# Shared expert down-projection weight preparation moved from the opening steps into the first unit's steps, on one PSUM bank

A Trainium2 kernel in raw Bass, reviewed for correctness before it was run.

## The reference

~~~python
import numpy as np
import jax
import jax.numpy as jnp
def _softmax(x, axis=-1):
    return jax.nn.softmax(x, axis=axis)
def _gelu(x):
    return jax.nn.gelu(x, approximate=True)
def _silu(x):
    return jax.nn.silu(x)
def _sigmoid(x):
    return jax.nn.sigmoid(x)
def _layernorm(x, axis=-1, eps=1e-05):
    m = jnp.mean(x, axis=axis, keepdims=True)
    v = jnp.var(x, axis=axis, keepdims=True)
    return (x - m) / jnp.sqrt(v + eps)
def _scatter_add(tgt, idx, src, axis=0):
    return tgt.at[idx].add(src)
def _segment_sum(src, seg, n):
    return jax.ops.segment_sum(src, seg, n)
kernel_name = 'mk_flamingo_gated_d1_seqx_r4_f1eb8e'
def setup_inputs(seed: int=0):
    np.random.seed(seed)
    _w = jnp.asarray
    def _rec_inputs():
        import jax
        import jax.numpy as jnp
        _rk = jax.random.key(seed)
        x = -0.0002928 + 1 * jax.random.normal(jax.random.fold_in(_rk, 1), (4, 1024, 256), jnp.float32)
        _lenS = 1024 - jax.random.randint(jax.random.fold_in(_rk, 7), (4,), 0, max(1, 1024 // 4) + 1, jnp.int32)
        _lenS2 = 77 - jax.random.randint(jax.random.fold_in(_rk, 8), (4,), 0, max(1, 77 // 4) + 1, jnp.int32)
        _ctx_1024P = jax.random.normal(jax.random.fold_in(_rk, 11), (4, 16, 256), jnp.float32)
        _ctx_1024c = jax.random.dirichlet(jax.random.fold_in(_rk, 511), 0.3 * jnp.ones((16,), jnp.float32), (4, 77))
        _ctx_1024t = jnp.einsum('bsk,bkd->bsd', _ctx_1024c, _ctx_1024P)
        _ctx_1024t = _ctx_1024t * jax.lax.rsqrt(jnp.mean(jnp.square(_ctx_1024t)) + 1e-12) * 0.953939
        ctx_1024 = -1.39393e-06 + 0.999914 * (_ctx_1024t + 0.3 * jax.random.normal(jax.random.fold_in(_rk, 611), (4, 77, 256), jnp.float32))
        _validS = jnp.arange(1024)[None, :] < _lenS[:, None]
        _validS2 = jnp.arange(77)[None, :] < _lenS2[:, None]
        _causal = jnp.tril(jnp.ones((1024, 1024), dtype=bool))
        mask_Bx1xSxS2_if1 = jnp.where(jnp.ones((4, 1, 1024, 77), dtype=bool), 1, 0).astype(jnp.int32)
        _g = jax.random.normal(jax.random.fold_in(_rk, 9001), (2, 1), jnp.float32)
        _g = jnp.sign(_g) * jnp.maximum(jnp.abs(_g), 1.0) + (_g == 0) * 1.0
        g_xattn = _g[0]
        g_ffn = _g[1]
        return (x, ctx_1024, mask_Bx1xSxS2_if1, g_xattn, g_ffn)
    x, ctx_1024, mask_Bx1xSxS2_if1, g_xattn, g_ffn = _rec_inputs()
    def _L0_xattn_setup():
        import jax, jax.numpy as jnp
        import numpy as np
        HIDDEN = 256
        N_HEAD = 16
        D_HEAD = HIDDEN // N_HEAD
        key = jax.random.key(seed)
        ks = jax.random.split(key, 12)
        B, S, H = (2, 512, HIDDEN)
        scale = 1.0 / np.sqrt(H)
        inp = {'q': jax.random.normal(ks[0], (B, S, H), jnp.float32), 'k': jax.random.normal(ks[1], (B, S, H), jnp.float32), 'v': jax.random.normal(ks[2], (B, S, H), jnp.float32), 'mask': jnp.ones((B, 1, S, S), jnp.int32), 'w_q': jax.random.normal(ks[3], (H, H), jnp.float32) * scale, 'b_q': jnp.zeros((H,), jnp.float32), 'w_k': jax.random.normal(ks[4], (H, H), jnp.float32) * scale, 'b_k': jnp.zeros((H,), jnp.float32), 'w_v': jax.random.normal(ks[5], (H, H), jnp.float32) * scale, 'b_v': jnp.zeros((H,), jnp.float32), 'w_o': jax.random.normal(ks[6], (H, H), jnp.float32) * scale, 'b_o': jnp.zeros((H,), jnp.float32)}
        return inp
    _L0_xattn_all = _L0_xattn_setup()
    _L0_xattn_in = {k: v for k, v in _L0_xattn_all.items() if k in ('w_q', 'b_q', 'w_k', 'b_k', 'w_v', 'b_v', 'w_o', 'b_o')}
    del _L0_xattn_all
    def _L0_ffn_setup():
        import jax, jax.numpy as jnp
        import numpy as np
        B, S, H, I, E, K = (4, 512, 256, 688, 4, 2)
        key = jax.random.key(seed)
        ks = jax.random.split(key, 8)
        inv_h = 1.0 / np.sqrt(H)
        inv_i = 1.0 / np.sqrt(I)
        return {'x': jax.random.normal(ks[0], (B, S, H), jnp.float32), 'gate_w': jax.random.normal(ks[1], (E, H), jnp.float32) * inv_h, 'eg': jax.random.normal(ks[2], (E, I, H), jnp.float32) * inv_h, 'eu': jax.random.normal(ks[3], (E, I, H), jnp.float32) * inv_h, 'ed': jax.random.normal(ks[4], (E, H, I), jnp.float32) * inv_i, 'sg': jax.random.normal(ks[5], (I, H), jnp.float32) * inv_h, 'su': jax.random.normal(ks[6], (I, H), jnp.float32) * inv_h, 'sd': jax.random.normal(ks[7], (H, I), jnp.float32) * inv_i}
    _L0_ffn_all = _L0_ffn_setup()
    _L0_ffn_in = {k: v for k, v in _L0_ffn_all.items() if k in ('gate_w', 'eg', 'eu', 'ed', 'sg', 'su', 'sd')}
    del _L0_ffn_all
    return {'x': x, 'ctx_1024': ctx_1024, 'mask_Bx1xSxS2_if1': mask_Bx1xSxS2_if1, 'g_xattn': g_xattn, 'g_ffn': g_ffn, 'L0_xattn_w_q': _L0_xattn_in['w_q'], 'L0_xattn_b_q': _L0_xattn_in['b_q'], 'L0_xattn_w_k': _L0_xattn_in['w_k'], 'L0_xattn_b_k': _L0_xattn_in['b_k'], 'L0_xattn_w_v': _L0_xattn_in['w_v'], 'L0_xattn_b_v': _L0_xattn_in['b_v'], 'L0_xattn_w_o': _L0_xattn_in['w_o'], 'L0_xattn_b_o': _L0_xattn_in['b_o'], 'L0_ffn_gate_w': _L0_ffn_in['gate_w'], 'L0_ffn_eg': _L0_ffn_in['eg'], 'L0_ffn_eu': _L0_ffn_in['eu'], 'L0_ffn_ed': _L0_ffn_in['ed'], 'L0_ffn_sg': _L0_ffn_in['sg'], 'L0_ffn_su': _L0_ffn_in['su'], 'L0_ffn_sd': _L0_ffn_in['sd']}
def reference(x, ctx_1024, mask_Bx1xSxS2_if1, g_xattn, g_ffn, L0_xattn_w_q, L0_xattn_b_q, L0_xattn_w_k, L0_xattn_b_k, L0_xattn_w_v, L0_xattn_b_v, L0_xattn_w_o, L0_xattn_b_o, L0_ffn_gate_w, L0_ffn_eg, L0_ffn_eu, L0_ffn_ed, L0_ffn_sg, L0_ffn_su, L0_ffn_sd):
    import jax
    import jax.numpy as jnp
    def _L0_xattn_ref(q, k, v, mask, w_q, b_q, w_k, b_k, w_v, b_v, w_o, b_o):
        import jax, jax.numpy as jnp
        import numpy as np
        HIDDEN = 256
        N_HEAD = 16
        D_HEAD = HIDDEN // N_HEAD
        B, Sq, H = q.shape
        Sk = k.shape[1]
        qh = (q @ w_q + b_q).reshape(B, Sq, N_HEAD, D_HEAD).transpose(0, 2, 1, 3)
        kh = (k @ w_k + b_k).reshape(B, Sk, N_HEAD, D_HEAD).transpose(0, 2, 1, 3)
        vh = (v @ w_v + b_v).reshape(B, Sk, N_HEAD, D_HEAD).transpose(0, 2, 1, 3)
        scores = jnp.einsum('bhqd,bhkd->bhqk', qh, kh) * D_HEAD ** (-0.5)
        scores = jnp.where(mask == 0, jnp.float32(-10000.0), scores)
        attn = jax.nn.softmax(scores, axis=-1)
        out = jnp.einsum('bhqk,bhkd->bhqd', attn, vh)
        out = out.transpose(0, 2, 1, 3).reshape(B, Sq, H)
        return out @ w_o + b_o
    def _L0_ffn_ref(x, gate_w, eg, eu, ed, sg, su, sd):
        import jax, jax.numpy as jnp
        import numpy as np
        B, S, H, I, E, K = (4, 512, 256, 688, 4, 2)
        xf = x.reshape(-1, x.shape[-1])
        scores = jax.nn.softmax(xf @ gate_w.T, axis=-1)
        topk_w, topk_idx = jax.lax.top_k(scores, K)
        topk_w = topk_w / (topk_w.sum(axis=-1, keepdims=True) + 1e-20)
        comb = jnp.sum(jax.nn.one_hot(topk_idx, E, dtype=x.dtype) * topk_w[..., None], axis=1)
        g = jax.nn.silu(jnp.einsum('nh,eih->eni', xf, eg))
        u = jnp.einsum('nh,eih->eni', xf, eu)
        y_exp = jnp.einsum('eni,ehi->enh', g * u, ed)
        y = jnp.einsum('enh,ne->nh', y_exp, comb)
        y = y + jax.nn.silu(xf @ sg.T) * (xf @ su.T) @ sd.T
        return y.reshape(x.shape)
    x = x + jnp.tanh(g_xattn[0]) * _L0_xattn_ref(_layernorm(x, axis=-1), ctx_1024, ctx_1024, mask_Bx1xSxS2_if1, L0_xattn_w_q, L0_xattn_b_q, L0_xattn_w_k, L0_xattn_b_k, L0_xattn_w_v, L0_xattn_b_v, L0_xattn_w_o, L0_xattn_b_o)
    x = x + jnp.tanh(g_ffn[0]) * _L0_ffn_ref(_layernorm(x, axis=-1), L0_ffn_gate_w, L0_ffn_eg, L0_ffn_eu, L0_ffn_ed, L0_ffn_sg, L0_ffn_su, L0_ffn_sd)
    return x
_drawn_inputs = setup_inputs
def setup_inputs(seed=0):
    import zlib
    import numpy as np
    out = dict(_drawn_inputs(seed))
    spreads = {'L0_xattn_b_q': (0.0, 0.1),
     'L0_xattn_b_k': (0.0, 0.1),
     'L0_xattn_b_v': (0.0, 0.1),
     'L0_xattn_b_o': (0.0, 0.1)}
    factors = {}
    for name, (base, spread) in spreads.items():
        noise = np.random.default_rng([zlib.crc32(name.encode()), seed]).standard_normal(out[name].shape)
        drawn = base * np.exp(spread * noise) if base else spread * noise
        out[name] = jnp.asarray(drawn.astype(out[name].dtype))
    for name, factor in factors.items():
        out[name] = (out[name] * factor).astype(out[name].dtype)
    return out
~~~

## The kernel before

This version passed the check below.

Parts that the change does not touch are left out, as marked.

~~~python
import concourse.bass as bass
from concourse import mybir
from contextlib import ExitStack
fp32 = mybir.dt.float32
f32r = mybir.dt.float32r
i32 = mybir.dt.int32
u8 = mybir.dt.uint8
ALU = mybir.AluOpType
ACT = mybir.ActivationFunctionType
AX = mybir.AxisListType
P = 128
B, S, H = 4, 1024, 256
SK = 77
NH, DH = 16, 16
N = B * S
NT = N // P
UT = 2
NU = NT // UT
UB = NU // B
KC = H // P
HH = NH // 2
HW = HH * SK
CH = 5
PW = CH * P
E = 4
EPS = 1e-5
CG = 32
GW_AT = 480
WARM = 20
TOPK = 2
FF = 688
FC = -(-FF // P)
FH = FF // 2
GU_CUTS = ((0, 512), (512, 1024), (1024, 2 * FF))
GUB = len(GU_CUTS)
FT = FF - (FC - 1) * P
LO_AT = P // 2
NS = (N * TOPK + E * (P - 1)) // P
BT = 4
WIDE = BT * P
NB = (N * TOPK - E * (WIDE - 1) + WIDE - 1) // WIDE
AFTER = NB * BT
SM = NS - AFTER
NX = NB + SM
CUT = FF - P // 2
TURN = 32
SIDES = P // TURN
ON_PE = 2
PASSES = ((0, 0), (0, 1), (1, 0))
XR = 6
NE = N * TOPK // P
EG = 8
NSP = NS + 1
LAST_UP = (FC - 1) * P + LO_AT
SGU = LAST_UP + FT
FIRST = 4
LATE = (NU + 2 - FIRST) // 2
SILU = LATE + 1
# ... lines 59 to 83 left out
def flamingo(nc, x, ctx_in, mask, g_x, g_f, w_q, b_q, w_k, b_k, w_v, b_v, w_o, b_o,
             gate_w, eg, eu, ed, sg, su, sd, out):
    xf = x.rearrange("b s h -> (b s) h")
    xn_d = nc.dram_tensor("xn_scratch", (N + P, H), fp32, kind="Internal").ap()
    xt_d = nc.dram_tensor("xt_scratch", (NU, P, KC * UT * P), fp32, kind="Internal").ap()
    x1_d = nc.dram_tensor("x1_scratch", (NU, P, UT * H), fp32, kind="Internal").ap()
    GU1, WD1 = KC * 2 * FF * 4, FC * H * 4
    GAP = KC * 2 * SGU * 4 - GU1 + 32
    GAP -= GAP % 32
    AT = [SB0, SB0 + E * GU1 + GAP]
    AT += [AT[1] + E * GU1 + GAP]
    AT += [AT[2] + E * WD1]
    REST = AT[3] + E * WD1
# ... lines 97 to 118 left out
def small_tiles(nc, v, sem, place, banks, s_add):
# ... lines 120 to 223 left out
    def on_vector(dve, last_results):
# ... lines 225 to 231 left out
        def step(j, k):
# ... lines 233 to 235 left out
            full = (FC - 1) * P
            nc.vector.tensor_tensor(hid[:, 0:full], p_gu[:, FF:FF + full], sil[:, 0:full], ALU.mult).then_inc(s_hid, 1)
            twice = [P, 2, FF - CUT]
            nc.vector.tensor_tensor(hid[:, full:FC * P].rearrange("p (b i) -> p b i", b=2),
# ... lines 240 to 271 left out
    def on_tensor(pe):
# ... lines 273 to 295 left out
        def hidden_T(j, second_bank=None):
            pe.wait_ge(s_hid, j + 1)
            wait(pe, s_hlo, j)
            for c in range(FC):
# ... lines 300 to 362 left out
def big_tiles(nc, v, m, place, banks):
# ... lines 364 to 445 left out
    def on_scalar(act):
# ... lines 447 to 466 left out
        def silu(n):
            c = n % FC
            act.wait_ge(s_gu, chunks_done(n + 1))
            if n >= 2:
                act.wait_ge(s_hid, chunks_done(n - 1))
            r = height(c)
            act.activation(sil[n % 2][0:r, :], p_gu[c % 2][0][0:r, :], ACT.Silu).then_inc(s_sil, 1)
        def h_hi(n):
            act.wait_ge(s_hid, chunks_done(n + 1))
            r = height(n % FC)
            act.activation(hT[n % 3][0][0:r, :], hid[n % 2][0:r, :], ACT.Copy).then_inc(s_hhi, 1)
        return hold, x_hi, weights_hi, silu, h_hi
    def on_vector(dve):
# ... lines 480 to 498 left out
        def weights_lo(n):
# ... lines 500 to 502 left out
            e = dve.snap(held[j % 2], min_val=0, max_val=E - 1)
            nc.vector.tensor_copy(copied(wst[n % 3][1], c), of_expert(1, e, c)).then_inc(s_wlo, 1)
        def inner(n):
            c = n % FC
            r = height(c)
            up = p_gu[c % 2][1][0:r, :] if c < FC - 1 else p_gu[c % 2][0][r:2 * r, :]
            dve.wait_ge(s_sil, chunks_done(n + 1))
            nc.vector.tensor_tensor(hid[n % 2][0:r, :], up, sil[n % 2][0:r, :], ALU.mult).then_inc(s_hid, 1)
        def h_lo(n):
            j, c = divmod(n, FC)
# ... lines 513 to 529 left out
    def on_tensor(pe):
# ... lines 531 to 541 left out
        def gate_up(j, c):
# ... lines 543 to 545 left out
            pe.wait_ge(s_whi, weights_done(n + 1))
            pe.wait_ge(s_wlo, weights_done(n + 1))
            if n >= 2:
                pe.wait_ge(s_hid, chunks_done(n - 1))
            r = height(c)
            for half in range(2 if c < FC - 1 else 1):
# ... lines 552 to 580 left out
def attend_share_route(nc, v):
# ... lines 582 to 589 left out
    with st:
        def ps(name, shape, dt=fp32):
            return st.enter_context(nc.psum_tensor(name, shape, dt))
        def sem(name):
            return st.enter_context(nc.semaphore(name))
# ... lines 595 to 725 left out
        (s_bst1, s_mv1, s_ve1, s_pw1, s_rs1, s_xh, s_xb, s_xT, s_xTc, s_q, s_qhi, s_qlo, s_blind, s_S, s_cp, s_max,
         s_exp, s_rec, s_P, s_T, s_Tc, s_PV, s_oT, s_Wo, s_x1, s_bst2, s_mv2, s_ve2, s_pw2, s_rs2, s_xn, s_xnT,
         s_xnc, s_xnhi, s_xnlo, s_lg, s_lgc, s_F, s_th, s_ah, s_hid, s_hhi, s_hlo, s_hlast, s_D, s_y, s_wtr, s_whi,
         s_wlo) = (sem("m" + n) for n in (
             "s_bst1 s_mv1 s_ve1 s_pw1 s_rs1 s_xh s_xb s_xT s_xTc s_q s_qhi s_qlo s_blind s_S s_cp s_max "
             "s_exp s_rec s_P s_T s_Tc s_PV s_oT s_Wo s_x1 s_bst2 s_mv2 s_ve2 s_pw2 s_rs2 s_xn s_xnT "
             "s_xnc s_xnhi s_xnlo s_lg s_lgc s_F s_th s_ah s_hid s_hhi s_hlo s_hlast s_D s_y s_wtr s_whi "
             "s_wlo").split())
        s_turn = sem("s_turn_dve")
        s_etr, s_ehi, s_elo = sem("s_etr"), sem("s_ehi"), sem("s_elo")
# ... lines 736 to 741 left out
        late = small_tiles(nc, v, sem, {"ring": ring, "x1in": (x1in_home, xns_home), "raw": (raw_home, tail_home),
                                        "spare": rest.sb},
                           (p_s[:, 0:GUB, :].rearrange("p b n -> p (b n)"), p_m, (p_s[:, 3, :], p_f[0]), p_t), s_add)
        big = big_tiles(nc, v, {"s_rows": s_rows, "s_placed": s_placed, "s_flip": s_flip, "s_xT": s_xnT, "s_xhi": s_xnhi, "s_xlo": s_xnlo, "s_whi": s_whi,
                                "s_wlo": s_wlo, "s_gu": s_F, "s_sil": s_th, "s_hid": s_hid, "s_hhi": s_hhi,
                                "s_hlo": s_hlo, "s_last": s_hlast, "s_y": s_D, "s_yo": s_y, "s_add": s_add,
                                "s_turn": s_turn, "weights": 11},
                        {"ring": ring, "raw": (raw_home, tail_home), "th": (th_home, yout_home),
                         "yout": (yout_home, xin_home), "xns": (xns_home, raw_home), "xin": (xin_home, x1in_home)},
                        ((p_m, p_t), ((p_s[:, 0, :], p_s[:, 1, :]), (p_s[:, 2, :], p_s[:, 3, :])), p_f))
        block = st.enter_context(nc.Block())
        VPIECES = sum(1 for _ in value_pieces())
        GU = [(k, c0, cn) for k in range(KC) for c0, cn in ((0, 4), (4, 2))]
        DN = [(0, c0, 2) for c0 in range(0, FC, 2)]
        groups = {"g": GU, "u": GU, "d": DN}
        PER = sum(len(groups[m]) for m in "gud")
        PIECES = NE // EG
# ... lines 759 to 763 left out
        def cols(ap, n=UT):
            return ap.rearrange("p (c t) -> p c t", c=n)
        wide_f = [p_f[0], p_s[:, 2, :], p_s[:, 3, :], p_f[1]]
        def four_banks(n, c):
            return n >= LATE or (n == LATE - 1 and c >= 2)
        def f_bank(n, c):
            use = 7 * n + c + (c >= 2)
            return wide_f[use % 4] if four_banks(n, c) else p_f[use % 2]
        def d_bank(n):
            use = 7 * (n + 1) + 2
            return wide_f[use % 4] if n + 1 >= LATE else p_f[use % 2]
        def t_bank(n, g):
            return p_s[:, 0, :] if n == NU - 1 and g % 2 else p_t[:, :]
        def e_bank(G):
            if G >= DOWN3:
                return (p_m, p_t)[(G - DOWN3) % 2]
            if G == DOWN3 - 1:
                return p_f[1]
            if G >= LAST3:
                return (p_s[:, 0, :], p_s[:, 1, :], p_t, p_f[0], p_s[:, 2, :])[(G - LAST3) % 5]
            return p_s[:, G % 2, :]
        def w_group(w):
            if w < 8:
                kind, k, part = "gu"[w // 4], w // 2 % 2, w % 2
                return kind, k, 4 * part, 4 - 2 * part
            return "d", 0, 2 * (w - 8), 2
        def w_pieces(w, k, j, c0, cn, bank):
            whole = min(cn, FC - 1 - c0) * P
            if c0 + cn < FC:
                yield w[:, k, j * SGU + c0 * P:j * SGU + c0 * P + whole], bank[:, 0:whole]
            elif j == 0:
                yield w[:, k, c0 * P:FF], bank[:, 0:FF - c0 * P]
            else:
                yield w[:, k, SGU + c0 * P:SGU + c0 * P + whole], bank[:, 0:whole]
                yield w[:, k, LAST_UP:LAST_UP + FT], bank[:, whole:whole + FT]
        def e_group(G):
            e, r = divmod(G, PER)
            if r < 2 * len(GU):
                return e, "gu"[r // len(GU)], *GU[r % len(GU)]
            return e, "d", *DN[r - 2 * len(GU)]
        def matrix_of(G):
            e, r = divmod(G, PER)
            return 3 * e + (r // len(GU) if r < 2 * len(GU) else 2)
        def groups_before(q):
            return q // 3 * PER + q % 3 * len(GU)
        def raw_count(q):
            return sum((16 if i % 3 == 2 else 32) for i in range(q + 1) if i % 2 == q % 2)
        def e_part(G, s):
# ... lines 812 to 818 left out
            return ewgu[s][:, e * KC + k, o + c0 * P:o + c0 * P + w], bank[:, 0:w]
        LAST3 = PER * (E - 1)
        DOWN3 = LAST3 + 2 * len(GU)
        AFTER_UNIT = {2: 8, 3: 10, 4: 10, 5: 11, 6: 12, 7: 13, 8: 15, 9: 15, 10: 15, 11: 16}
# ... lines 823 to 825 left out
        def _(sp):
# ... lines 827 to 865 left out
            def expert_matrix(q):
                if q < 2:
                    sp.wait_ge(s_wtr, PER)
                else:
                    sp.wait_ge(s_etr, groups_before(q - 1))
# ... lines 871 to 891 left out
            def step(i):
                if i + 3 >= XR and has(i + 3):
                    load_x(i + 3)
                if i >= 1 and has(i + 2):
                    load_mask(i + 2)
                if i == 2:
                    sp.wait_ge(s_z, 1)
                    sp.dma_start(v["xn_d"][N:N + P, :], zeros[:, :]).then_inc(s_init, 16)
                    sp.dma_start(out[N:N + P, :], zeros[:, :]).then_inc(s_init, 16)
                n = (i - FIRST) // 2
                odd = (i - FIRST) % 2
                if i == FIRST:
                    load_rows(1)
                    expert_matrix(0)
                    expert_matrix(1)
                if i > FIRST and not odd:
                    load_rows(n + 1)
                if has(i - 2):
                    store_x1(i - 2)
                    store_xn(i - 2)
                if i > FIRST and not odd:
                    store_y(n - 1)
                    load_x1(n + 1)
                if has(i - 2):
                    store_xnT(i - 2)
                if i == 1:
                    sp.wait_ge(s_wtr, 4)
                    sp.dma_start(raw[0][:, 0:KC * FF].rearrange("p (c i) -> p c i", i=FF),
                                 v["sd"].rearrange("(c p) i -> p c i", p=P)).then_inc(s_sraw["d"], 16)
                if i == FIRST - 2:
                    load_rows(0)
                    load_x1(0)
                if i == FIRST - 1:
                    load_x1(1)
                if i > 0 and (i - 1) // UB + 1 < B:
# ... lines 927 to 948 left out
            place = big["sync"](sp)
            sp.wait_ge(s_etr, PER * E)
            sp.wait_ge(s_tail, 2 * E + 2)
            for j in range(ON_PE, NB):
# ... lines 953 to 958 left out
        def _(pool):
# ... lines 960 to 1034 left out
            def tails(e):
                q = 3 * e + 2
                pool.wait_ge(s_raw[q % 2], raw_count(q))
                if e == 0:
                    pool.wait_ge(s_wtr, PER)
                else:
                    pool.wait_ge(s_etr, PER * e)
                src = raw[q % 2][:, 0:KC * FF].rearrange("p (c i) -> p c i", i=FF)[:, :, CUT:FF]
                pool.tensor_copy(tail[:, :, 0:LO_AT], src).then_inc(s_tail, 1)
# ... lines 1044 to 1291 left out
        def _(act):
# ... lines 1293 to 1341 left out
            def gate(n, c):
                act.wait_ge(s_F, FC * n + c + 1)
                wait(act, s_hid, FC * n + c - 3)
                r = P if c < FC - 1 else FT
                share, bank = th[0:r, (FC * n + c) % 4, :], f_bank(n, c)[0:r, 0:UT * P]
                if n < SILU:
                    act.activation(share, bank, ACT.Tanh, scale=0.5).then_inc(s_th, 1)
                else:
                    act.activation(share, bank, ACT.Silu).then_inc(s_th, 1)
            def h_hi(n, c):
                act.wait_ge(s_hid, FC * n + c + 1)
                wait(act, s_D, n)
                if n == 0:
                    act.wait_ge(s_wpad, 4)
                r = P if c < FC - 1 else FT
                act.activation(hT[0][0:r, c, :], hid[0:r, c, :], ACT.Copy).then_inc(s_hhi, 1)
            def w_hi(w):
                kind, k, c0, cn = w_group(w)
                act.wait_ge(s_wtr, w + 1)
                bank = p_f[w % 2]
                if kind == "d":
                    last = act.activation(swd[0][:, c0:c0 + cn, :], bank[:, :].rearrange("p (c h) -> p c h", h=H),
                                          ACT.Copy)
                else:
                    for dst, src in w_pieces(swgu[0], k, "gu".index(kind), c0, cn, bank):
                        last = act.activation(dst, src, ACT.Copy)
                last.then_inc(s_whi, 1)
            def e_hi(G):
                kind = e_group(G)[1]
                act.wait_ge(s_etr, G + 1)
                if G == 0:
                    act.wait_ge(s_Wo, NU)
                    act.wait_ge(s_xb, NU)
                if G == 2 * PER:
                    act.wait_ge(s_spread, PIECES)
                    for k in range(2):
# ... lines 1378 to 1403 left out
            def first_steps():
# ... lines 1405 to 1408 left out
                q_hi(1)
                w_hi(0)
                exps(0, 2)
                w_hi(1)
                w_hi(2)
                exps(0, 3)
                t_copy(0, 0)
                w_hi(3)
                xT_copy(2)
                exps(1, 0)
                t_copy(0, 1)
                w_hi(4)
                q_hi(2)
                t_copy(0, 2)
# ... lines 1423 to 1425 left out
                exps(1, 2, 0, HH // 2)
                w_hi(5)
                exps(1, 2, HH // 2)
                exps(1, 3)
                w_hi(6)
                exps(2, 0)
                t_copy(1, 0)
                exps(2, 1, 0, HH // 2)
                xT_copy(3)
                t_copy(1, 1)
                w_hi(7)
                exps(2, 1, HH // 2)
                q_hi(3)
                t_copy(1, 2)
                t_copy(1, 3)
                w_hi(8)
                xn_copy(0)
                exps(2, 2)
                exps(2, 3)
                lg_copy(0)
                exps(3, 0, 0, HH // 2)
                t_copy(2, 0)
                w_hi(9)
                exps(3, 0, HH // 2)
                t_copy(2, 1)
                xT_copy(4)
                exps(3, 1, 0, HH // 2)
                t_copy(2, 2)
                exps(3, 1, HH // 2)
                q_hi(4)
                t_copy(2, 3)
                w_hi(10)
                xn_hi(0)
                xn_copy(1)
                exps(3, 2)
                exps(3, 3)
            def even_step(i):
                n = (i - FIRST) // 2
                gate(n, 0)
                if n > 0:
                    h_hi(n - 1, 3)
                if has(i - 3):
                    lg_copy(i - 3)
                if n > 0:
# ... lines 1470 to 1477 left out
                    xT_copy(i + 1)
                if has(i):
                    exps(i, 0, HH // 2)
                gate(n, 1)
                if has(i - 1):
                    t_copy(i - 1, 1)
                if has(i):
                    exps(i, 1, 0, HH // 2)
                if has(i + 1):
                    q_hi(i + 1)
                if has(i - 1):
                    t_copy(i - 1, 2)
                if has(i):
                    exps(i, 1, HH // 2)
                if has(i - 1):
                    t_copy(i - 1, 3)
                if has(i + 2):
                    normed(i + 2)
                if has(i - 2):
                    xn_copy(i - 2)
                if has(i):
                    exps(i, 2)
                    exps(i, 3)
                xn_hi(n + 1)
            def odd_step(i):
                n = (i - FIRST) // 2
                if has(i - 3):
                    lg_copy(i - 3)
                h_hi(n, 0)
                h_hi(n, 1)
                if has(i - 1):
                    t_copy(i - 1, 0)
                if has(i):
                    exps(i, 0)
                gate(n, 2)
                if has(i - 1):
                    t_copy(i - 1, 1)
                if has(i + 1):
                    xT_copy(i + 1)
                gate(n, 3)
                if has(i - 1):
                    t_copy(i - 1, 2)
                h_hi(n, 2)
                if has(i + 1):
                    q_hi(i + 1)
# ... lines 1523 to 1538 left out
            first_steps()
            for i in range(FIRST, NU + 2, 2):
                even_step(i)
                odd_step(i + 1)
# ... lines 1543 to 1755 left out
        def _(dve):
# ... lines 1757 to 1833 left out
            def inner(n, c):
# ... lines 1835 to 1845 left out
                if c < FC - 1:
                    wait(dve, s_hlo, (FC - 1) * (n - 1) + c + 1)
                nc.vector.tensor_tensor(hid[0:r, c, :], up, half_gate, ALU.mult).then_inc(s_hid, 1)
            def last_lo(n):
                dve.wait_ge(s_hhi, FC * (n + 1))
                nc.vector.tensor_tensor(hT[0][LO_AT:LO_AT + FT, FC - 1, :], hid[0:FT, FC - 1, :],
                                        hT[0][0:FT, FC - 1, :], ALU.subtract).then_inc(s_hlast, 1)
            def result(n):
                dve.wait_ge(s_D, n + 1)
                dve.wait_ge(s_x1in[n % 2], 16 * (n // 2 + 1))
                wait(dve, s_out[n % 2], 16 * (n // 2))
                if n == 0:
                    dve.wait_ge(s_init, 32)
                nc.vector.scalar_tensor_tensor(out=yout[:, n % 2, :, :], in0=cols(d_bank(n)[:, :]),
                                               scalar=(tgfh if n < SILU else tgf)[:, :], in1=x1in[:, n % 2, :, :], op0=ALU.mult,
                                               op1=ALU.add).then_inc(s_y, 1)
            def w_lo(w):
                kind, k, c0, cn = w_group(w)
                dve.wait_ge(s_whi, w + 1)
                bank = p_f[w % 2]
                if kind == "d":
                    last = nc.vector.tensor_tensor(swd[1][:, c0:c0 + cn, :], bank[:, :].rearrange("p (c h) -> p c h", h=H),
                                                   swd[0][:, c0:c0 + cn, :], ALU.subtract)
                else:
                    j = "gu".index(kind)
                    for (dst, src), (hi, _) in zip(w_pieces(swgu[1], k, j, c0, cn, bank),
                                                   w_pieces(swgu[0], k, j, c0, cn, bank)):
                        last = nc.vector.tensor_tensor(dst, src, hi, ALU.subtract)
                last.then_inc(s_wlo, 1)
            def e_lo(G):
                dve.wait_ge(s_ehi, G + 1)
                dst, src = e_part(G, 1)
# ... lines 1878 to 1902 left out
            for k in range(KC):
                nc.vector.tensor_copy(ctxT[:, k, SK:B * SK], p_f[k][:, 0:(B - 1) * SK]).then_inc(s_ctxT, 1)
            dve.wait_ge(s_bias, 48)
            dve.wait_ge(s_kps, 1)
# ... lines 1907 to 1914 left out
            def context_values(k):
                dve.wait_ge(s_vps, k + 1)
                nc.vector.tensor_tensor(vall[:, 2 * k:2 * k + 2, :], cols(p_f[k][0:SK, :]),
                                        bv[:, :].unsqueeze(1).broadcast_to([SK, 2, H]), ALU.add).then_inc(s_vall, 1)
            def rest_of_start():
# ... lines 1920 to 1928 left out
            def first_steps():
# ... lines 1930 to 1939 left out
                recip(0, 1)
                w_lo(0)
                half_max(0, 3)
                w_lo(1)
                recip(0, 2)
                w_lo(2)
                keys_lo(1, B, 1)
                half_max(1, 0)
                recip(0, 3)
                no_sight(2)
                w_lo(3)
                half_max(1, 1)
                recip(1, 0)
                stats_1(3)
                half_max(1, 2)
                w_lo(4)
                last_t_copy(0)
                q_lo(2)
                half_max(1, 3)
                recip(1, 1)
                recip(1, 2)
                w_lo(5)
                attention_out(0)
                half_max(2, 0)
                recip(1, 3)
                half_max(2, 1)
                attended(0)
                no_sight(3)
                stats_2(0)
                half_max(2, 2)
                normed_2(0)
                recip(2, 0)
                w_lo(6)
                q_lo(3)
                stats_1(4)
                recip(2, 1)
                last_t_copy(1)
                w_lo(7)
                w_lo(8)
                half_max(2, 3)
                recip(2, 2)
                attention_out(1)
                half_max(3, 0)
                recip(2, 3)
                attended(1)
                stats_2(1)
                half_max(3, 1)
                stats_1(5)
                half_max(3, 2)
                recip(3, 0)
                normed_2(1)
                q_lo(4)
                w_lo(9)
                last_t_copy(2)
                w_lo(10)
                recip(3, 1)
                half_max(3, 3)
                no_sight(4)
                recip(3, 2)
            def even_step(i):
                n = (i - FIRST) // 2
                if has(i - 2):
                    attention_out(i - 2)
                if has(i):
                    half_max(i, 0)
                if has(i + 2):
                    stats_1(i + 2)
# ... lines 2007 to 2013 left out
                if n > 0:
                    last_lo(n - 1)
                inner(n, 0)
                if has(i):
                    recip(i, 0)
                if has(i - 2):
                    normed_2(i - 2)
                if has(i + 1):
                    no_sight(i + 1)
                inner(n, 1)
                if has(i + 1):
                    q_lo(i + 1)
                if has(i):
                    half_max(i, 2)
                if has(i - 1):
                    last_t_copy(i - 1)
                if has(i):
                    half_max(i, 3)
                    recip(i, 1)
                    recip(i, 2)
                if n > 0:
                    result(n - 1)
            def odd_step(i):
                n = (i - FIRST) // 2
                if has(i + 2):
                    stats_1(i + 2)
                if has(i - 2):
                    attention_out(i - 2)
                if has(i - 1):
                    recip(i - 1, 3)
                if has(i):
                    half_max(i, 0)
                    half_max(i, 1)
                if has(i - 2):
                    attended(i - 2)
                    stats_2(i - 2)
                inner(n, 2)
                if has(i):
                    recip(i, 0)
                if has(i + 1):
                    no_sight(i + 1)
                inner(n, 3)
                if has(i - 2):
                    normed_2(i - 2)
                if has(i + 1):
# ... lines 2059 to 2070 left out
            first_steps()
            for i in range(FIRST, NU + 2, 2):
                even_step(i)
                odd_step(i + 1)
# ... lines 2075 to 2387 left out
        def _(pe):
# ... lines 2389 to 2497 left out
                    for k in range(KC):
                        for q, (w, x) in enumerate(PASSES):
                            last = nc.tensor.matmul(bank[:, j * UT * P:(j + 1) * UT * P],
                                                    swgu[w][:, k, j * SGU + c * P:j * SGU + (c + 1) * P],
                                                    xns[x][:, n % 2, k, :],
                                                    start=(k == 0 and q == 0), stop=(k == KC - 1 and q == 2))
                if part != 0:
                    last.then_inc(s_F, 1)
            def gate_up_waits(n, c):
                if c == 0:
                    pe.wait_ge(s_xnlo, n + 1)
                    if n == 0:
                        pe.wait_ge(s_wlo, PER)
                        pe.wait_ge(s_wpad, 4)
                if four_banks(n, c):
                    if n == LATE - 1 and c == 2:
                        pe.wait_ge(s_exp, 4 * NU)
                    if c < FC - 1:
                        pe.wait_ge(s_hid, FC * n + c - (3 if c < 2 else 2))
                    else:
                        pe.wait_ge(s_y, n)
                elif c == 0:
                    wait(pe, s_hid, FC * (n - 1) + 5)
                elif c == 3:
                    wait(pe, s_y, n)
                    pe.wait_ge(s_hid, FC * n + 2)
                elif c == 1:
                    wait(pe, s_hid, FC * n)
                else:
                    pe.wait_ge(s_hid, FC * n + c - (c != 2))
            def down(n, part=None):
                if part != 1:
                    pe.wait_ge(s_hlo, (FC - 1) * (n + 1))
                    pe.wait_ge(s_hlast, n + 1)
                    if n < LATE - 1:
                        pe.wait_ge(s_hid, FC * (n + 1) + 1)
                    elif n < NU - 1:
                        pe.wait_ge(s_hid, FC * (n + 1) - 1)
                    else:
                        pe.wait_ge(s_hid, FC * NU)
                bank = d_bank(n)
                for t in range(UT) if part is None else (part,):
                    at = slice(t * P, (t + 1) * P)
                    for c in range(FC - 1):
                        for q, (x, w) in enumerate(PASSES):
                            nc.tensor.matmul(bank[:, t * H:(t + 1) * H], hT[x][:, c, at], swd[w][:, c, :],
                                             start=(c == 0 and q == 0), stop=False)
                    for w in range(2):
                        last = nc.tensor.matmul(bank[:, t * H:(t + 1) * H], hT[0][:, FC - 1, at], swd[w][:, FC - 1, :],
                                                start=False, stop=(w == 1))
                if part != 0:
                    last.then_inc(s_D, 1)
            def w_T(w):
                kind, k, c0, cn = w_group(w)
                if w < 2:
                    pe.wait_ge(s_vall, 2)
                else:
                    pe.wait_ge(s_wlo, w - 1)
                bank = p_f[w % 2]
                src_raw = raw["gud".index(kind) % 2]
                pe.wait_ge(s_sraw[kind], 16 if kind == "d" else 32)
                if kind == "d":
                    if c0 + cn == FC:
                        pe.wait_ge(s_tail, 2)
                    for c in range(c0, c0 + cn):
                        for kk in range(KC):
                            src = tail[:, kk, :] if c == FC - 1 else src_raw[:, kk * FF + c * P:kk * FF + (c + 1) * P]
                            last = nc.tensor.transpose(bank[:, (c - c0) * H + kk * P:(c - c0) * H + (kk + 1) * P],
                                                       src, ident[:, :])
                else:
                    for c in range(c0, c0 + cn):
# ... lines 2569 to 2572 left out
            def e_T(G):
                e, kind, k, c0, cn = e_group(G)
                q = matrix_of(G)
                if G < 2:
                    pe.wait_ge(s_p, 1)
                elif G < LAST3:
                    pe.wait_ge(s_elo, G - 1)
                elif G < LAST3 + 5:
                    pe.wait_ge(s_elo, LAST3)
                    pe.wait_ge(s_hid, FC * (NU - 1) + 4)
                elif G < LAST3 + 2 * len(GU):
                    pe.wait_ge(s_elo, G - 4)
                elif G == DOWN3 + 2:
                    pe.wait_ge(s_elo, DOWN3 + 1)
                bank = e_bank(G)
# ... lines 2588 to 2610 left out
            for k in range(KC):
                for b in range(1, B):
                    last = nc.tensor.transpose(p_f[k][:, (b - 1) * SK:b * SK], ctx_sb[:, b, k * P:(k + 1) * P],
                                               ident[0:SK, 0:SK])
            last.then_inc(s_ctxps, 1)
# ... lines 2616 to 2637 left out
            def values_of_context(half):
                if half == 0:
                    pe.wait_ge(s_wv, 16)
                for b in range(2 * half, 2 * half + 2):
                    for k in range(KC):
                        last = nc.tensor.matmul(p_f[half][0:SK, b % 2 * H:(b % 2 + 1) * H],
                                                ctxT[:, k, b * SK:(b + 1) * SK], wv[:, k, :],
                                                start=(k == 0), stop=(k == KC - 1))
                last.then_inc(s_vps, 1)
            def first_steps():
# ... lines 2648 to 2653 left out
                q_T(1)
                w_T(0)
                scores(0, 3)
                w_T(1)
                w_T(2)
                scores(1, 0)
                w_T(3)
                prob_T(0, 0)
                x_T(2)
                scores(1, 1)
                w_T(4)
                prob_T(0, 1)
                q_T(2)
# ... lines 2667 to 2669 left out
                prob_T(0, 4)
                w_T(5)
                scores(1, 3)
                prob_v(0)
                scores(2, 0)
                w_T(6)
                prob_T(1, 0)
                scores(2, 1)
                out_proj(0)
                w_T(7)
                x_T(3)
                scores(2, 2)
                prob_T(1, 1)
                q_T(3)
                prob_T(1, 2)
                prob_T(1, 3)
                w_T(8)
                xn_T(0)
                prob_T(1, 4)
                scores(2, 3)
                logits(0)
                prob_v(1)
                scores(3, 0)
                w_T(9)
                out_proj(1)
                prob_T(2, 0)
                scores(3, 1)
                x_T(4)
                prob_T(2, 1)
                w_T(10)
                scores(3, 2)
                prob_T(2, 2)
                q_T(4)
                prob_T(2, 3)
                scores(3, 3)
                prob_T(2, 4)
                xn_T(1)
                logits(1)
                prob_v(2)
            def even_step(i):
                n = (i - FIRST) // 2
                if has(i):
                    scores(i, 0)
# ... lines 2713 to 2718 left out
                    prob_T(i - 1, 0)
                if has(i + 1):
                    x_T(i + 1)
                gate_up(n, 1)
                if has(i - 1):
                    prob_T(i - 1, 1)
                if has(i + 1):
                    q_T(i + 1)
                if has(i - 1):
                    prob_T(i - 1, 2)
                if n > 0:
                    down(n - 1, 0)
                if has(i - 1):
                    prob_T(i - 1, 3)
                if has(i):
                    scores(i, 2)
                    scores(i, 3)
                if has(i - 2):
                    xn_T(i - 2)
                if has(i - 1):
                    prob_T(i - 1, 4)
                if n > 0:
                    down(n - 1, 1)
                if has(i - 2):
                    logits(i - 2)
                if has(i - 1):
                    prob_v(i - 1)
            def odd_step(i):
                n = (i - FIRST) // 2
                gate_up(n, 2, 0)
                if has(i):
                    scores(i, 0)
                    scores(i, 1)
                if has(i - 1):
                    prob_T(i - 1, 0)
                if has(i - 2):
                    out_proj(i - 2)
                if has(i - 1):
                    prob_T(i - 1, 1)
                gate_up(n, 2, 1)
                gate_up(n, 3, 0)
                if has(i + 1):
                    x_T(i + 1)
                gate_up(n, 3, 1)
                if has(i - 1):
# ... lines 2764 to 2783 left out
            first_steps()
            for i in range(FIRST, NU + 2, 2):
                even_step(i)
                odd_step(i + 1)
# ... lines 2788 to 2927 left out
            def big_step(j, c):
# ... lines 2929 to 2940 left out
                if c >= 2:
                    if j == 0 and c == 2:
                        pe.wait_ge(s_elo, PER * E)
                    big_down(j, c - 2)
                if c == 2 and j + 1 < ON_PE:
# ... lines 2946 to 2953 left out
            def banks_of_gate():
                pe.wait_ge(s_hid, FC * (NU + NB))
            def last_of_blocks():
                big_down(NB - 1, FC - 2, BT // 2, BT)
# ... lines 2958 to 2962 left out
_INS = ['x', 'ctx_1024', 'mask_Bx1xSxS2_if1', 'g_xattn', 'g_ffn', 'L0_xattn_w_q', 'L0_xattn_b_q', 'L0_xattn_w_k',
        'L0_xattn_b_k', 'L0_xattn_w_v', 'L0_xattn_b_v', 'L0_xattn_w_o', 'L0_xattn_b_o', 'L0_ffn_gate_w', 'L0_ffn_eg',
        'L0_ffn_eu', 'L0_ffn_ed', 'L0_ffn_sg', 'L0_ffn_su', 'L0_ffn_sd']
def kernel(**inputs):
# ... lines 2967 to 2972 left out
    for name in _INS:
        a = _np.ascontiguousarray(inputs[name])
        arrays[f"in_{name}"] = a
        args.append(nc.dram_tensor(f"in_{name}", a.shape, _mybir.dt.from_np(a.dtype), kind="ExternalInput").ap())
    args.append(nc.dram_tensor("out_rows", (N + P, H), _mybir.dt.float32, kind="ExternalOutput").ap())
# ... lines 2978 to 2981 left out
~~~

## The change

The transposes and hi/lo splits of the shared down weights (`w` = 8, 9, 10) leave the crowded opening steps and run during the first gate/up unit. That unit has no earlier `down`, so its turn of `p_f[0]` is idle. All three groups use `p_f[0]` through `w_bank`. The first gate/up then waits only for the eight gate and up groups, and the first two expert matrices are loaded one unit later because `raw[0]` holds `sd` for longer.

~~~diff
--- before.py
+++ after.py
@@ -786,8 +786,10 @@
             if w < 8:
                 kind, k, part = "gu"[w // 4], w // 2 % 2, w % 2
                 return kind, k, 4 * part, 4 - 2 * part
             return "d", 0, 2 * (w - 8), 2
+        def w_bank(w):
+            return p_f[w % 2] if w < 8 else p_f[0]
         def w_pieces(w, k, j, c0, cn, bank):
             whole = min(cn, FC - 1 - c0) * P
             if c0 + cn < FC:
                 yield w[:, k, j * SGU + c0 * P:j * SGU + c0 * P + whole], bank[:, 0:whole]
@@ -901,8 +903,9 @@
                 n = (i - FIRST) // 2
                 odd = (i - FIRST) % 2
                 if i == FIRST:
                     load_rows(1)
+                if i == FIRST + 2:
                     expert_matrix(0)
                     expert_matrix(1)
                 if i > FIRST and not odd:
                     load_rows(n + 1)
@@ -1357,9 +1360,9 @@
                 act.activation(hT[0][0:r, c, :], hid[0:r, c, :], ACT.Copy).then_inc(s_hhi, 1)
             def w_hi(w):
                 kind, k, c0, cn = w_group(w)
                 act.wait_ge(s_wtr, w + 1)
-                bank = p_f[w % 2]
+                bank = w_bank(w)
                 if kind == "d":
                     last = act.activation(swd[0][:, c0:c0 + cn, :], bank[:, :].rearrange("p (c h) -> p c h", h=H),
                                           ACT.Copy)
                 else:
@@ -1437,25 +1440,22 @@
                 exps(2, 1, HH // 2)
                 q_hi(3)
                 t_copy(1, 2)
                 t_copy(1, 3)
-                w_hi(8)
                 xn_copy(0)
                 exps(2, 2)
                 exps(2, 3)
                 lg_copy(0)
                 exps(3, 0, 0, HH // 2)
                 t_copy(2, 0)
-                w_hi(9)
                 exps(3, 0, HH // 2)
                 t_copy(2, 1)
                 xT_copy(4)
                 exps(3, 1, 0, HH // 2)
                 t_copy(2, 2)
                 exps(3, 1, HH // 2)
                 q_hi(4)
                 t_copy(2, 3)
-                w_hi(10)
                 xn_hi(0)
                 xn_copy(1)
                 exps(3, 2)
                 exps(3, 3)
@@ -1486,8 +1486,10 @@
                 if has(i + 1):
                     q_hi(i + 1)
                 if has(i - 1):
                     t_copy(i - 1, 2)
+                if n == 0:
+                    w_hi(8)
                 if has(i):
                     exps(i, 1, HH // 2)
                 if has(i - 1):
                     t_copy(i - 1, 3)
@@ -1496,8 +1498,11 @@
                 if has(i - 2):
                     xn_copy(i - 2)
                 if has(i):
                     exps(i, 2)
+                if n == 0:
+                    w_hi(9)
+                if has(i):
                     exps(i, 3)
                 xn_hi(n + 1)
             def odd_step(i):
                 n = (i - FIRST) // 2
@@ -1506,8 +1511,10 @@
                 h_hi(n, 0)
                 h_hi(n, 1)
                 if has(i - 1):
                     t_copy(i - 1, 0)
+                if n == 0:
+                    w_hi(10)
                 if has(i):
                     exps(i, 0)
                 gate(n, 2)
                 if has(i - 1):
@@ -1861,9 +1868,9 @@
                                                op1=ALU.add).then_inc(s_y, 1)
             def w_lo(w):
                 kind, k, c0, cn = w_group(w)
                 dve.wait_ge(s_whi, w + 1)
-                bank = p_f[w % 2]
+                bank = w_bank(w)
                 if kind == "d":
                     last = nc.vector.tensor_tensor(swd[1][:, c0:c0 + cn, :], bank[:, :].rearrange("p (c h) -> p c h", h=H),
                                                    swd[0][:, c0:c0 + cn, :], ALU.subtract)
                 else:
@@ -1974,9 +1981,8 @@
                 stats_1(4)
                 recip(2, 1)
                 last_t_copy(1)
                 w_lo(7)
-                w_lo(8)
                 half_max(2, 3)
                 recip(2, 2)
                 attention_out(1)
                 half_max(3, 0)
@@ -1988,11 +1994,9 @@
                 half_max(3, 2)
                 recip(3, 0)
                 normed_2(1)
                 q_lo(4)
-                w_lo(9)
                 last_t_copy(2)
-                w_lo(10)
                 recip(3, 1)
                 half_max(3, 3)
                 no_sight(4)
                 recip(3, 2)
@@ -2022,16 +2026,20 @@
                     no_sight(i + 1)
                 inner(n, 1)
                 if has(i + 1):
                     q_lo(i + 1)
+                if n == 0:
+                    w_lo(8)
                 if has(i):
                     half_max(i, 2)
                 if has(i - 1):
                     last_t_copy(i - 1)
                 if has(i):
                     half_max(i, 3)
                     recip(i, 1)
                     recip(i, 2)
+                if n == 0:
+                    w_lo(9)
                 if n > 0:
                     result(n - 1)
             def odd_step(i):
                 n = (i - FIRST) // 2
@@ -2042,8 +2050,10 @@
                 if has(i - 1):
                     recip(i - 1, 3)
                 if has(i):
                     half_max(i, 0)
+                if n == 0:
+                    w_lo(10)
                     half_max(i, 1)
                 if has(i - 2):
                     attended(i - 2)
                     stats_2(i - 2)
@@ -2506,9 +2516,9 @@
             def gate_up_waits(n, c):
                 if c == 0:
                     pe.wait_ge(s_xnlo, n + 1)
                     if n == 0:
-                        pe.wait_ge(s_wlo, PER)
+                        pe.wait_ge(s_wlo, 8)
                         pe.wait_ge(s_wpad, 4)
                 if four_banks(n, c):
                     if n == LATE - 1 and c == 2:
                         pe.wait_ge(s_exp, 4 * NU)
@@ -2519,8 +2529,10 @@
                 elif c == 0:
                     wait(pe, s_hid, FC * (n - 1) + 5)
                 elif c == 3:
                     wait(pe, s_y, n)
+                    if n == 0:
+                        pe.wait_ge(s_wlo, PER)
                     pe.wait_ge(s_hid, FC * n + 2)
                 elif c == 1:
                     wait(pe, s_hid, FC * n)
                 else:
@@ -2550,11 +2562,16 @@
             def w_T(w):
                 kind, k, c0, cn = w_group(w)
                 if w < 2:
                     pe.wait_ge(s_vall, 2)
+                elif w < 8:
+                    pe.wait_ge(s_wlo, w - 1)
+                elif w == 8:
+                    pe.wait_ge(s_wlo, 8)
+                    pe.wait_ge(s_hid, 1)
                 else:
-                    pe.wait_ge(s_wlo, w - 1)
-                bank = p_f[w % 2]
+                    pe.wait_ge(s_wlo, w)
+                bank = w_bank(w)
                 src_raw = raw["gud".index(kind) % 2]
                 pe.wait_ge(s_sraw[kind], 16 if kind == "d" else 32)
                 if kind == "d":
                     if c0 + cn == FC:
@@ -2682,22 +2699,19 @@
                 prob_T(1, 1)
                 q_T(3)
                 prob_T(1, 2)
                 prob_T(1, 3)
-                w_T(8)
                 xn_T(0)
                 prob_T(1, 4)
                 scores(2, 3)
                 logits(0)
                 prob_v(1)
                 scores(3, 0)
-                w_T(9)
                 out_proj(1)
                 prob_T(2, 0)
                 scores(3, 1)
                 x_T(4)
                 prob_T(2, 1)
-                w_T(10)
                 scores(3, 2)
                 prob_T(2, 2)
                 q_T(4)
                 prob_T(2, 3)
@@ -2727,8 +2741,10 @@
                 if has(i - 1):
                     prob_T(i - 1, 2)
                 if n > 0:
                     down(n - 1, 0)
+                else:
+                    w_T(8)
                 if has(i - 1):
                     prob_T(i - 1, 3)
                 if has(i):
                     scores(i, 2)
@@ -2738,8 +2754,10 @@
                 if has(i - 1):
                     prob_T(i - 1, 4)
                 if n > 0:
                     down(n - 1, 1)
+                else:
+                    w_T(9)
                 if has(i - 2):
                     logits(i - 2)
                 if has(i - 1):
                     prob_v(i - 1)
@@ -2747,8 +2765,11 @@
                 n = (i - FIRST) // 2
                 gate_up(n, 2, 0)
                 if has(i):
                     scores(i, 0)
+                if n == 0:
+                    w_T(10)
+                if has(i):
                     scores(i, 1)
                 if has(i - 1):
                     prob_T(i - 1, 0)
                 if has(i - 2):
~~~

## The check

The check is the build for the chip, then a run in the instruction-level simulator with its race detector on. The run must end, and the outputs must be finite and agree with the reference within bounds. The ways it can end:

A. it passes
B. a data race: two accesses to the same memory (SBUF, PSUM or DRAM) that nothing orders, a PSUM bank conflict among them
C. a semaphore race: a wait that different increments can meet, or an increment or clear that is not ordered with a wait and can change what the wait sees
D. deadlock or hang: instructions wait on each other for ever, whether the build finds the cycle, the simulator stops, or the run times out
E. NaN or inf turns up in an output or on the way
F. wrong values: finite, but they differ from the reference by more than the check allows
G. a read of memory that was never written or still holds another tile's data, or an access out of bounds
H. the build refuses the kernel: no space, an operand or instruction that the hardware rules do not allow, or a check of the builder such as low-precision accumulation
I. the chip stops the program with an error

## The review, before the run

Constants: FC = 6, PER = 11, NU = 16, FIRST = 4. The main loop runs even steps 4, 6, ..., 16 and odd steps 5, 7, ..., 17, with `n = (i - FIRST) // 2`.

**Bank `p_f[0]`.** `f_bank(0, c)` gives `p_f[0]` for c = 0 and 3, and `p_f[1]` for c = 1 and 2. Rotation slot 2 belongs to `down(n - 1)`, so it is empty at n = 0.
- `w_T(8)` waits `s_wlo` 8 and `s_hid` 1. Groups 6 and 7 are then drained and `inner(0, 0)` has read the bank.
- `w_T(9)` and `w_T(10)` wait `s_wlo` 9 and 10, the previous reader of the same bank.
- `gate_up(0, 3)` waits `pe.wait_ge(s_wlo, PER)` before it overwrites the bank.
- `w_hi` and `w_lo` use the same `w_bank(w)`. Safe.

**Bank `p_f[1]`.** `gate_up(0, 1)` follows the c = 0 wait on `s_wlo` 8, so `w_lo(7)` has finished. Safe.

**`swgu` and `swd`.** Eight groups complete `swgu`. `down(0)` comes after `gate_up(0, 3)` in PE order, so `swd` is complete. Safe.

**`raw`.** `expert_matrix(0)` and `expert_matrix(1)` still wait `s_wtr` 11. SP now blocks on that in step 6, and `w_T(10)` is in PE's step 5. Safe.

**Order in steps 4 and 5.**
- `w_lo(9)` follows `recip(4, 2)`, while ACT runs `exps(4, 2)` before `w_hi(9)`. No cycle.
- `w_hi(10)` follows `t_copy(4, 0)`, which needs `prob_T(4, 0)`. PE issues that after `w_T(10)` and `scores(5, 1)`.
- `recip(4, 3)` precedes `w_lo(10)` on the Vector engine. No cycle there either.

**Vector `odd_step`: the least trusted place.** The new text reads:

`if has(i): half_max(i, 0)`
`if n == 0: w_lo(10)` followed, at the same depth as `w_lo(10)`, by `half_max(i, 1)`.

The old `half_max(i, 1)` line has been captured by the new `if n == 0:`. On PE and ACT the insertion is followed by a fresh `if has(i):`. Here it is not.

At i = 5, n is 0 and the call still happens. At i = 7, 9, 11, 13 and 15, n is 1 to 5 and it is skipped. Five of the 64 half-maxima are never issued.

The bodies of `half_max` and `exps` are not shown. The names and the use of `4 * NU` for `s_exp` imply one `s_max` increment per half and a wait of `4 * i + s + 1` in `exps(i, s)`. On that reading:
- After `half_max(7, 0)`, `s_max` is 29. `exps(7, 1)` needs 30 and gets it only from `half_max(7, 2)`. Everything after is one behind.
- `exps(7, 3)` needs 32 and gets it from `half_max(8, 0)`.
- In step 8, ACT runs `exps(8, 1, 0, HH // 2)` before `q_hi(9)`. Its wait for 34 now needs `half_max(8, 2)`.
- The Vector engine runs `q_lo(9)` before `half_max(8, 2)`, and `q_lo(9)` needs `q_hi(9)`.

That is a closed cycle: ACT waits for the Vector engine and the Vector engine waits for ACT. Even if hidden order let step 8 through, the total reaches only 59 against a final wait of 64.

**Other outcomes before the stall.** The late count makes each `exps` wait longer, not shorter, so no new unordered access appears. `exps(7, 1)` would use an old maximum. That is probably finite, since softmax tolerates a shifted bias, and the run would not reach a comparison. A single engine, in order, increments `s_max`, so no semaphore race arises. Operand shapes and dtypes are unchanged, so a build refusal is unlikely.

Chances: A 2%, B 3%, C 1%, D 90%, E 1%, F 2%, G 1%, H 0%, I 0%.

Forecast: D.

## The result

The version deadlocked.

~~~text
DeadlockException: Deadlock detected!
simulate(): machine quiescent with 29 timeline(s) still parked — deadlock:
  core 0 I-10774: parked on DeviceAcquire { device: Engine { engine: PE, component: WAIT_STAGE }, role: OTHER, parts: DeviceParts { mask: 65535, mode: 0 } }
  core 0 I-10774: parked on SemWait { wait: SyncWait { sync_type: semaphore, id: 184, ant_name: Some("ms_Tc"), wait_mode: sem_ge_imm, wait_value: Some(34), wait_reg: None }, receive_overhead_ns: 29 }
  core 0 I-10775: parked on DeviceAcquire { device: Engine { engine: PE, component: WAIT_STAGE }, role: OTHER, parts: DeviceParts { mask: 65535, mode: 0 } }
  core 0 I-10776: parked on DeviceAcquire { device: Engine { engine: PE, component: WAIT_STAGE }, role: OTHER, parts: DeviceParts { mask: 65535, mode: 0 } }
  core 0 I-10777: parked on DeviceAcquire { device: Engine { engine: PE, component: WAIT_STAGE }, role: OTHER, parts: DeviceParts { mask: 65535, mode: 0 } }
  core 0 I-10779: parked on DeviceAcquire { device: Engine { engine: PE, component: WAIT_STAGE }, role: OTHER, parts: DeviceParts { mask: 65535, mode: 0 } }
  core 0 I-10780: parked on DeviceAcquire { device: Engine { engine: PE, component: WAIT_STAGE }, role: OTHER, parts: DeviceParts { mask: 65535, mode: 0 } }
  core 0 I-10781: parked on DeviceAcquire { device: Engine { engine: PE, component: WAIT_STAGE }, role: OTHER, parts: DeviceParts { mask: 65535, mode: 0 } }
  core 0 I-10782: parked on DeviceAcquire { device: Engine { engine: PE, component: WAIT_STAGE }, role: OTHER, parts: DeviceParts { mask: 65535, mode: 0 } }
  core 0 I-1196: parked on SemWait { wait: SyncWait { sync_type: semaphore, id: 181, ant_name: Some("ms_rec"), wait_mode: sem_ge_imm, wait_value: Some(30), wait_reg: None }, receive_overhead_ns: 35 }
  core 0 I-1198: parked on DeviceAcquire { device: Engine { engine: Pool, component: WAIT_STAGE }, role: OTHER, parts: DeviceParts { mask: 65535, mode: 0 } }
  core 0 I-1200: parked on DeviceAcquire { device: Engine { engine: Pool, component: WAIT_STAGE }, role: OTHER, parts: DeviceParts { mask: 65535, mode: 0 } }
  core 0 I-1202: parked on DeviceAcquire { device: Engine { engine: Pool, component: WAIT_STAGE }, role: OTHER, parts: DeviceParts { mask: 65535, mode: 0 } }
  core 0 I-2972: parked on SemWait { wait: SyncWait { sync_type: semaphore, id: 179, ant_name: Some("ms_max"), wait_mode: sem_ge_imm, wait_value: Some(30), wait_reg: None }, receive_overhead_ns: 4 }
  core 0 I-409: parked on SemWait { wait: SyncWait { sync_type: semaphore, id: 196, ant
~~~

## The repair

A later version passed the same check. Against the failing version:

~~~diff
--- before.py
+++ after.py
@@ -2045,21 +2045,21 @@
                 n = (i - FIRST) // 2
                 if has(i + 2):
                     stats_1(i + 2)
                 if has(i - 2):
                     attention_out(i - 2)
                 if has(i - 1):
                     recip(i - 1, 3)
                 if has(i):
                     half_max(i, 0)
+                    half_max(i, 1)
                 if n == 0:
                     w_lo(10)
-                    half_max(i, 1)
                 if has(i - 2):
                     attended(i - 2)
                     stats_2(i - 2)
                 inner(n, 2)
                 if has(i):
                     recip(i, 0)
                 if has(i + 1):
                     no_sight(i + 1)
                 inner(n, 3)
~~~

## Why

The fault is one block in the Vector engine's `odd_step`:

- `if has(i): half_max(i, 0)`
- `if n == 0: w_lo(10)`, with `half_max(i, 1)` at the same depth below it

Before the change, `half_max(i, 1)` stood under `if has(i):`. The inserted `if n == 0:` captured it. Here `n = (i - FIRST) // 2` with FIRST = 4. At i = 5, n is 0 and the call is still made. At i = 7, n is 1 and it is dropped, as it is at 9, 11, 13 and 15.

**The count.** The bodies of `half_max` and `exps` are left out, so one `s_max` increment per call is inferred from the names. Units 0 to 6 give 28 and `half_max(7, 0)` gives 29. The wait for `exps(7, 1)` would be 4·7 + 1 + 1 = 30. The tool prints a wait on `ms_max` for 30, which is the first value the missing call leaves short.

**The other waits fit step 7.**
- `ms_rec` at 30, printed beside parked Pool instructions, fits a Pool wait on the second reciprocal of unit 7. By the same count that is `recip(7, 1)`, which needs the exponentials of that half.
- `ms_Tc` at 34 is a PE wait. With five copies a unit, 34 = 5·6 + 4, which fits the wait of `prob_T(6, 4)` for the fourth copy, `t_copy(6, 3)`.

**Code order, then who waits.** In ACT's `odd_step`, `exps(i, 0)`, `t_copy(i - 1, 2)` and `q_hi(i + 1)` are shown. `exps(i, 1)` and `t_copy(i - 1, 3)` are not, so they lie in the left-out lines after them. If the `ms_max` waiter is ACT at `exps(7, 1)`, then `t_copy(6, 3)` stands behind it, because PE still lacks that copy. The shown `even_step` has that order. On PE, `prob_T(i - 1, 4)` lies in the left-out tail of its `odd_step`. On the Vector engine, `half_max(7, 2)`, the next call that could raise `s_max` to 30, lies in its own left-out tail.

So ACT waits for a Vector increment, and PE waits for an ACT copy. The increment does not come. The printed message is cut off before it names a Vector waiter, so it does not settle why.

Whatever the local order, five of 64 increments are missing. A total of 59 cannot meet a last wait of 64, if `exps` waits as inferred.

**The repair.** It puts `half_max(i, 1)` back under `if has(i):`, directly after `half_max(i, 0)`, and leaves only `w_lo(10)` under `if n == 0:`. All five calls return, so this cures the fault rather than silencing the check. The call now also precedes `w_lo(10)`. That order is not what cures it: a second `if has(i):` after `w_lo(10)` should serve as well (not run).

The rest of the change is untouched by the repair, and the repaired version passed with it: `w_bank`, the waits in `w_T` and `gate_up_waits`, the moved `w_T`, `w_hi` and `w_lo` calls on the other paths, and the later `expert_matrix` loads. None of those lines caused the deadlock.

## On a chip

Yes: the increments are absent from the instruction stream, so the engines would wait for ever and the execute would time out. This rests on the code and on the Trainium skill page "Debugging Trainium Hangs", which gives unsatisfiable semaphore waits as a usual cause of kernel hangs. No run on a chip is shown.

## The review in hindsight

The forecast and the cause were right. The deciding step was reading the inserted `if n == 0:` against the line below it and asking in which trips the call survives: "At i = 7, 9, 11, 13 and 15, n is 1 to 5 and it is skipped." Counting to 29 against a wait of 30 then gave the very number the tool printed.

The flaw is the place of the stall. The review says `exps(7, 1)` "needs 30 and gets it only from `half_max(7, 2)`", and goes on to a cycle in step 8. That assumes `half_max(7, 2)` completes while ACT is still parked. The run stopped with the wait at 30 unmet, so it did not.

The order in the odd steps' tails and the body of `half_max` are left out, so the exact stall could not be read. The shown `even_step` has `t_copy(i - 1, 3)` behind `exps(i, 1, HH // 2)`, so a late maximum also holds back the PE's `prob_T` and whatever queues behind it. The line about the total, 59 against 64, did not depend on hidden order and was the firmer argument.

## What to carry to other kernels

When a guarded call is inserted into a block, read the line after it and check which guard it now belongs to; then list the loop trips in which it still runs. A first trip that satisfies both guards hides the loss, so count the increments over all trips against the last wait. When the same insertion is made in several engine streams, compare them: here `if has(i):` is reopened after `w_T(10)` on PE and after `w_hi(9)` on ACT, and it is not reopened after `w_lo(10)` on the Vector engine.
